# A change to a kernel

A Trainium2 kernel in raw Bass. Each change is traced through the code before it is run; then its result is given, and at the end why.

## The inputs

From the reference program:

~~~python
kernel_name = 'mk_gnn_preln_d1_gnn_r8_5a9f36'
_drawn_inputs = setup_inputs
def setup_inputs(seed: int=0):
    np.random.seed(seed)
    _w = jnp.asarray
    def _rec_inputs():
        import jax
        import jax.numpy as jnp
        _gk = jax.random.key(seed)
        x = -0.000202 + 1 * jax.random.normal(jax.random.fold_in(_gk, 1), (6250, 64), jnp.float32)
        src = jax.random.randint(jax.random.fold_in(_gk, 2), (200000,), 0, 6250, jnp.int32)
        dst = jax.random.randint(jax.random.fold_in(_gk, 3), (200000,), 0, 6250, jnp.int32)
        _o = jnp.argsort(dst, stable=True)
        src = src[_o]
        dst = dst[_o]
        return (x, src, dst)
    x, src, dst = _rec_inputs()
    def _L0_gnn_setup():
        import jax, jax.numpy as jnp
        import numpy as np
        N_NODES = 12500
        N_EDGES = 200000
        D = 64
        def _ngcf_conv(x, W1, W2, src, dst, n_nodes):
            ones = jnp.ones(src.shape[0], dtype=x.dtype)
            deg_out = jnp.clip(jax.ops.segment_sum(ones, src, num_segments=n_nodes), 1.0)
            deg_in = jnp.clip(jax.ops.segment_sum(ones, dst, num_segments=n_nodes), 1.0)
            norm = jax.lax.rsqrt(deg_out[src] * deg_in[dst])
            h_src = x[src]
            h_dst = x[dst]
            msg = (h_src @ W1 + h_src * h_dst @ W2) * norm[:, None]
            agg = jax.ops.segment_sum(msg, dst, num_segments=n_nodes)
            return x @ W1 + agg
        key = jax.random.key(seed)
        ks = jax.random.split(key, 8)
        s = 1.0 / np.sqrt(D)
        return {'x': jax.random.normal(ks[0], (N_NODES, D), dtype=jnp.float32), 'edge_src': jax.random.randint(ks[1], (N_EDGES,), 0, N_NODES, dtype=jnp.int32), 'edge_dst': jax.random.randint(ks[2], (N_EDGES,), 0, N_NODES, dtype=jnp.int32), 'W1_1': jax.random.normal(ks[3], (D, D), dtype=jnp.float32) * s, 'W2_1': jax.random.normal(ks[4], (D, D), dtype=jnp.float32) * s, 'W1_2': jax.random.normal(ks[5], (D, D), dtype=jnp.float32) * s, 'W2_2': jax.random.normal(ks[6], (D, D), dtype=jnp.float32) * s}
    _L0_gnn_all = _L0_gnn_setup()
    _L0_gnn_in = {k: v for k, v in _L0_gnn_all.items() if k in ('W1_1', 'W2_1', 'W1_2', 'W2_2')}
    del _L0_gnn_all
    return {'x': x, 'src': src, 'dst': dst, 'L0_gnn_W1_1': _L0_gnn_in['W1_1'], 'L0_gnn_W2_1': _L0_gnn_in['W2_1'], 'L0_gnn_W1_2': _L0_gnn_in['W1_2'], 'L0_gnn_W2_2': _L0_gnn_in['W2_2']}
def setup_inputs(seed=0):
    import zlib
    import numpy as np
    out = dict(_drawn_inputs(seed))
    spreads = {}
    factors = {}
    for name, (base, spread) in spreads.items():
        noise = np.random.default_rng([zlib.crc32(name.encode()), seed]).standard_normal(out[name].shape)
        drawn = base * np.exp(spread * noise) if base else spread * noise
        out[name] = jnp.asarray(drawn.astype(out[name].dtype))
    for name, factor in factors.items():
        out[name] = (out[name] * factor).astype(out[name].dtype)
    return out
~~~

## The kernel

This version passes the check below. Parts that the changes do not touch are left out, as marked.

~~~python
from contextlib import ExitStack
import concourse.bass as bass
from concourse import mybir
from concourse.alu_op_type import AluOpType as ALU
ACT = mybir.ActivationFunctionType
DT = mybir.dt
F32, I32, U32, I16, U16, U8 = DT.float32, DT.int32, DT.uint32, DT.int16, DT.uint16, DT.uint8
BF16, E4, E5, F32R = DT.bfloat16, DT.float8e4, DT.float8e5, DT.float32r
X_AXIS = mybir.AxisListType.X
N = 6250
E = 200000
D = 64
P = 128
NT = 49
NPAD = NT * P
EPS = 1e-5
HEAD = 522
NHEAD = 3 * P
EROWS = HEAD * (NHEAD + 2)
EPAIRS = HEAD * NHEAD + 2 * P
FAR = 8191
TILES = 25
WIN = P + 1
EC = 1566
EDGE_CUTS = (0, 170, 519, 868, 1217, EC)
NB = 13
BLOCK_TILES = [[0]] + [[2 * n - 1, 2 * n] for n in range(1, NB)]
BLOCK_NODES = [[NT - 1]] + [list(range(4 * (n - 1), 4 * n)) for n in range(1, NB)]
TILE_ID = [TILES - 1] + list(range(TILES - 1))
GROUPS = [P // 2] + [P] * (TILES - 1)
NARROW = [*range(24), NT - 1]
WIDE = range(24, 48)
# ... lines 33 to 39 stand in the diff
L2_ORDER = [11, 12] + list(range(1, 11)) + [0]
PER_BANK = 10
LAG = 10
CHECK = 1563
def slot(t):
    return t if t == NT - 1 else (t & ~3) + 2 * (t & 1) + ((t >> 1) & 1)
def x2_slot(t):
    return 0 if t == NT - 1 else t + 1
def column(hi):
    if hi == NT - 1:
        return hi
    return (hi & ~15) + 4 * (hi & 3) + ((hi >> 2) & 3)
class Line:
    def __init__(self, sem):
        self.sem, self.count, self.steps, self.seen = sem, 0, [], {}
        self.fast = None
    def after(self, *marks):
        for sem, value in marks:
            if self.seen.get(sem.name, 0) < value:
                self.seen[sem.name] = value
                self.steps.append(lambda e, s=sem, v=value: e.wait_ge(s, v))
    def do(self, fn):
        self.count += 1
        self.steps.append(lambda e: fn(e).then_inc(self.sem, 1))
        return (self.sem, self.count)
    def plain(self, fn):
        self.steps.append(fn)
    def dma(self, chan, fn):
        chan.count += 16
        self.steps.append(lambda e: fn(e).then_inc(chan.sem, 16))
        return (chan.sem, chan.count)
    def begin_general(self):
        self.fast, self.steps = self.steps, []
    def run(self, e, flag, flag_mark):
        for step in self.fast:
            step(e)
        e.wait_ge(*flag_mark)
        general = e.value_load(flag, min_val=0, max_val=1)
        with e.If(general):
            for step in self.steps:
                step(e)
def alternate(*parts):
    parts = list(parts)
    while parts:
        parts = [p for p in parts if next(p, parts) is not parts]
class Chan:
    def __init__(self, sem):
        self.sem, self.count = sem, 0
def ngcf_program(nc, x, srcp, headp, dstp, pairs, w11, w21, w12, w22, out):
    ctx = ExitStack()
    sb = lambda name, shape, dt: ctx.enter_context(nc.sbuf_tensor(name, shape, dt))
    sem = lambda name: ctx.enter_context(nc.semaphore(name))
    chan = lambda name: Chan(sem(name))
    spill = nc.dram_tensor("spill", [NB - 3, P, NT * 512], U8).ap()
    keep = nc.dram_tensor("keep", [P, TILES * WIN], I16).ap()
    spill0 = nc.dram_tensor("spill0", [P, NT * P], U8).ap()
    table = [nc.dram_tensor(f"table{i}", [NPAD, D], F32).ap() for i in range(2)]
    PE, DVE, AC, PO, SP = (Line(sem("s_" + n)) for n in ("pe", "dve", "act", "pool", "sp"))
    xx = sb("xx", [P, 25 * P], F32)
    X1_at = nc.sbuf_base
    X1 = sb("X1", [P, len(NARROW) * 384 + len(WIDE) * 512], U8)
    zone_at = nc.sbuf_base
    zone = sb("zone", [P, 2 * NT * 512 + NT * 512], U8)
    code_at = nc.sbuf_base
    code = sb("code", [P, 46080], U8)
    K16 = sb("K16", [P, 4, 2 * P], I16)
    pool_at = nc.sbuf_base
    pool = sb("pool", [P, 9216 + 3 * 4096], U8)
    scratch_at = nc.sbuf_base
    scratch = sb("scratch", [P, 13312], U8)
    l2ring = sb("l2ring", [P, 2, HEAD], I32)
    elring = sb("elring", [P, 4, WIN, 2], I32)
    h1p = sb("h1p", [P, 256], F32)
    rring = sb("rring", [P, 2, WIN], I16)
    krow = sb("krow", [P, 4, WIN], I16)
    room = scratch[:, :].bitcast(I16)
    prep = scratch[:, 0:3072].bitcast(I16).rearrange("p (a b) -> p a b", b=256)
    yl, yh = (scratch[:, o:o + 4096].bitcast(U32).rearrange("p (a b) -> p a b", b=256) for o in (3072, 7168))
    mask = scratch[:, 11264:13312].bitcast(BF16).rearrange("p (a b) -> p a b", b=512)
    identb = sb("identb", [P, P], BF16)
# ... lines 120 to 151 left out
    wide0 = [over(f"wide0_{i}", at, n * P).rearrange("p (t w) -> p t w", w=P)
# ... lines 153 to 161 left out
    S = x1bytes[:, 0:4 * EC].bitcast(I32)
# ... lines 163 to 187 left out
    pk = ctx.enter_context(nc.psum_tensor("pk", [P, 512], F32))
# ... lines 189 to 214 left out
        DVE.do(lambda e, t=t: e.memset(t[0:64, 64:128], 0.0))
# ... lines 216 to 225 left out
    DVE.do(lambda e: e.tensor_scalar(nb1[:, :], g2[:, :], -1.0, 0.5, op0=ALU.mult, op1=ALU.add))
    DVE.after(m_h)
    v_head = DVE.do(lambda e: e.tensor_scalar(headf[:, :], headi[:, :], -1.0, -0.5, op0=ALU.mult, op1=ALU.add))
    v_bias = DVE.do(lambda e: e.tensor_scalar(rb[:, :], g2[:, :], 2.0, None, op0=ALU.add))
    a_beyond, t_found, a_blk, v_base = {}, [], [], []
# ... lines 231 to 233 left out
    def find_blocks():
# ... lines 235 to 240 left out
        t_found.append(m)
        AC.after(m, v_hb)
        a_blk.append(AC.do(lambda e: e.activation(blk[:, :], pk[:, 448:448 + TILES], ACT.Relu, bias=hbias[:, 0:1], scale=0.5)))
    def block_bases():
        DVE.after(a_blk[0])
        v_base.append(DVE.do(lambda e: e.tensor_scalar(base[:, :], blk[:, :], float(HEAD), HEAD / 2.0, op0=ALU.mult, op1=ALU.add)))
# ... lines 247 to 257 left out
    def count_block(s):
# ... lines 259 to 262 left out
        a_off[s] = AC.do(lambda e: e.activation(off[:, s:s + 1], acc2[:, s:s + 1], ACT.Identity,
                                                bias=base[:, s:s + 1], scale=-0.5))
# ... lines 265 to 271 left out
    def rel(s):
# ... lines 273 to 275 left out
        a_rr[s] = AC.do(lambda e: e.activation(rring[:, s % 2, :], elring[:, s % 4, :, 1], ACT.Relu,
                                               bias=rb[:, s:s + 1], scale=-1.0))
    def key_rows(s):
# ... lines 279 to 281 left out
        v_krow[s] = DVE.do(lambda e: e.scalar_tensor_tensor(krow[:, s % 4, :], rring[:, s % 2, :], -8192.0,
                                                            elring[:, s % 4, :, 0], op0=ALU.mult, op1=ALU.add))
# ... lines 284 to 290 left out
    def key_transpose(n):
        PE.after(p_ident)
        if n >= 2:
            PE.after(v_din[0 if n == 2 else n - 1], *v_total)
        for i, s in enumerate(BLOCK_TILES[n]):
            PE.after(v_krow[s])
            t_tr[s] = PE.do(lambda e, i=i, s=s: e.transpose(
                key_bank(n)[:, 64 * i:64 * i + 64].bitcast(BF16), krow[:, s % 4, 0:P].bitcast(BF16), identb[:, :]))
    def block_keys(n):
        return K16[:, n % 4, 0:sum(GROUPS[s] for s in BLOCK_TILES[n])]
    def key_store(n):
        keys = block_keys(n)
        w = keys.shape[-1]
        DVE.after(t_tr[BLOCK_TILES[n][-1]])
        if n >= 4:
            DVE.after(v_prep[n - 4])
        if n >= 1:
            DVE.after(v_mask[n - 1])
        v_key[n] = DVE.do(lambda e: e.tensor_scalar(keys, key_bank(n)[:, 0:w // 2].bitcast(I16), 16384.0, None, op0=ALU.add))
        DVE.after(v_key[n])
        if n >= 2:
            DVE.after(t_din[n - 2])
        m = mask[:, n % 2, 0:2 * w].rearrange("p (g r) -> p g r", r=2)
        bit = m[:, :, 1].bitcast(I16)
        v_bit = DVE.do(lambda e: e.tensor_single_scalar(bit, keys, 0x2000, op=ALU.bitwise_and))
        DVE.do(lambda e: e.tensor_single_scalar(m[:, :, 0], keys, 8192.0, op=ALU.is_lt))
        DVE.after(v_bit)
        v_mask[n] = DVE.do(lambda e: e.tensor_single_scalar(m[:, :, 1], bit, 8192.0, op=ALU.is_equal))
# ... lines 319 to 361 left out
    def edge_powers(i):
# ... lines 363 to 368 left out
        mr = AC.do(lambda e: e.activation(r, m, ACT.Identity, bias=hbias[:, 2:3], scale=-1.0))
        AC.do(lambda e: e.activation(y[:, 1, :], m.bitcast(F32), ACT.Copy, scale=2.0 ** 95))
        AC.after(mr)
        a_power[i] = AC.do(lambda e: e.activation(y[:, 0, :], r.bitcast(F32), ACT.Copy))
    def edge_last(i):
# ... lines 374 to 376 left out
        a_last[i] = AC.do(lambda e: e.activation(edge_words(i)[1][:, :, 8], h, ACT.Relu, bias=hbias[:, 3:4], scale=32.0))
    def edge_values(i):
# ... lines 379 to 382 left out
        v_value[i] = DVE.do(lambda e: e.scalar_tensor_tensor(value.bitcast(F32), dg, -3.0, mh.bitcast(F32), op0=ALU.add, op1=ALU.mult))
# ... lines 384 to 386 left out
        for k, sign in enumerate((-1.0, 1.0)):
            a_value[i] = AC.do(lambda e, k=k, sign=sign: e.activation(yv[:, k, :], value.bitcast(F32), ACT.Relu, scale=sign))
# ... lines 389 to 429 left out
    def inverse_steps(src, dst, t0=0, t1=NT):
# ... lines 431 to 440 left out
        m = DVE.do(lambda e: e.scalar_tensor_tensor(c, c, -0.5, s_, op0=ALU.mult, op1=ALU.mult))
        yield
        DVE.after(m)
        v_inv[0] = DVE.do(lambda e: e.scalar_tensor_tensor(d, c, 1.5, b, op0=ALU.add, op1=ALU.mult))
# ... lines 445 to 452 left out
    total = pk[:, 384:384 + NT]
    def out_histogram():
        AC.after(t_hist[len(EDGE_CUTS) - 2])
        a_hist.append(AC.do(lambda e: e.activation(hist, pb[0][0:64, 0:33], ACT.Copy, scale=16384.0)))
    def out_digits():
# ... lines 458 to 465 left out
        v_digits.append(DVE.do(lambda e: e.tensor_copy(digits, digit)))
        DVE.do(lambda e: e.tensor_reduce(chk[0:64, 17:18], hist, axis=X_AXIS, op=ALU.max))
    t_total, v_total = [], []
    def out_sums():
        PE.after(*v_digits, p_perm)
        for u in range(2):
            m = PE.do(lambda e, u=u: e.matmul(total, perm[:, 64 - 64 * u:192 - 64 * u], digits[:, u, :], start=(u == 0), stop=(u == 1)))
        t_total.append(m)
    def out_degrees():
        DVE.after(*t_total)
        m = DVE.do(lambda e: e.tensor_single_scalar(dout, total, 1.0, op=ALU.max))
        v_total.append(DVE.do(lambda e: e.tensor_reduce(chk[:, 18:19], total, axis=X_AXIS, op=ALU.add)))
# ... lines 478 to 480 left out
    def norm_mean(loaded):
# ... lines 482 to 484 left out
        return DVE.do(lambda e: e.tensor_single_scalar(mean, mean, -1.0 / D, op=ALU.mult))
    def first_means():
# ... lines 487 to 489 left out
        DVE.do(lambda e: e.tensor_single_scalar(mean[:, 0:MEAN], mean[:, 0:MEAN], -1.0 / D, op=ALU.mult))
    def tile_means(tiles):
        AC.after(m_x, p_ident)
        for t in tiles:
            junk = cut(scratch, 3072 + 256 * (t - MEAN), 256, F32)
            a_mean[t] = AC.do(lambda e, t=t, junk=junk: e.activation(junk, xrv[:, t, :], ACT.Copy, scale=-1.0 / D,
# ... lines 496 to 503 left out
    def norm_scale_a():
        DVE.after(*a_sq.values())
        root(var, DVE.do(lambda e: e.tensor_scalar(var, var, 1.0 / D, EPS, op0=ALU.mult, op1=ALU.add)))
# ... lines 507 to 510 left out
    def norm_shift():
        split = lambda t, o: t[:, 0:48].rearrange(o, a=2, b=2)
        DVE.after(*a_mean.values(), *t_found)
# ... lines 514 to 516 left out
        v_shift.append(DVE.do(lambda e: e.tensor_add(hv[:, 48], xrv[:, 48], mean[:, 48:49].to_broadcast([P, D]))))
# ... lines 518 to 527 left out
    def norm_relu(m):
        DVE.after(m)
        n = RELU
        v_h.append(DVE.do(lambda e: e.scalar_tensor_tensor(hv[:, 0:n, :], hv[:, 0:n, :], 0.0, bcast(rstd, range(n)),
                                                           op0=ALU.max, op1=ALU.mult)))
        AC.after(m)
        for q in range(n, NT):
            m = AC.do(lambda e, q=q: e.activation(hv[:, q, :], hv[:, q, :], ACT.Relu, scale=rstd[:, q:q + 1]))
        v_h.append(m)
# ... lines 537 to 539 left out
    def norm_apply(t, m, to):
        AC.after(m)
        AC.do(lambda e: e.activation(to[:, t, :], xrv[:, t, :], ACT.Relu, bias=mean[:, t:t + 1], scale=rstd[:, t:t + 1]))
# ... lines 543 to 546 left out
    def h_transpose(n):
# ... lines 548 to 560 left out
        a_xx0[n] = AC.do(lambda e: e.activation(xx[:, block_cols(n)], bank[:, 0:w], ACT.Copy))
# ... lines 562 to 564 left out
    def first_products(blocks):
# ... lines 566 to 581 left out
        q_done.append(AC.do(lambda e: e.activation(to, bank[:, 0:o], ACT.Copy)))
# ... lines 583 to 599 left out
    def split_input(m_rout):
# ... lines 601 to 611 left out
        for k in range(last + 2):
            if k < last:
# ... lines 614 to 619 left out
                a_hi[k] = AC.do(lambda e, k=k, n=n: e.activation(part(k, 0), F[k % 2](n), ACT.Copy))
            if 0 <= k - 1 < last:
# ... lines 622 to 627 left out
                else:
# ... lines 629 to 632 left out
                    a_mid[q] = AC.do(lambda e, q=q, n=n: e.activation(part(q, 1), R[q % 2](n), ACT.Copy))
# ... lines 634 to 640 left out
    v_prep, v_low, v_high, v_code, t_built, a_built = {}, {}, {}, {}, {}, {}
# ... lines 642 to 650 left out
        ts(P1, 3, 10, AND, SHL)
        yield
        m1 = ts(P2, 0x1C, 5, AND, SHL)
        yield
        ts(KK, 5, 3, SHR, AND)
        yield
        ts(QQ, 11, 0xB, SHR, AND)
        yield
        DVE.after(m1)
        m3 = DVE.do(lambda e: e.scalar_tensor_tensor(c(EL), c(P1), 16256.0, c(P2), op0=ALU.add, op1=ALU.add))
        yield
        ts(EH, 0x780, 1, AND, SHL)
        DVE.after(m3)
        m4 = ts(P2, 0x2000, 6, AND, SHR)
        yield
        DVE.after(m4)
        v_prep[n] = DVE.do(lambda e: e.scalar_tensor_tensor(c(EH), c(EH), 16256.0, c(P2), op0=ALU.add, op1=ALU.add))
    def prepare(n):
        alternate(prepare_steps(n))
    def pick(n, y, which, e_):
        w = sum(GROUPS[s] for s in BLOCK_TILES[n])
        DVE.after(v_prep[n])
        if n:
            DVE.after(v_code[BLOCK_TILES[n - 1][-1]])
        for k in range(4):
            m = DVE.do(lambda e, k=k: e.scalar_tensor_tensor(y[:, k, 0:w], which[:, 0:w], float(k), e_[:, 0:w].bitcast(BF16),
                                                             op0=ALU.is_equal, op1=ALU.mult))
        return m
    def low_values(n):
        v_low[n] = pick(n, yl, KK, EL)
    def high_values(n):
        v_high[n] = pick(n, yh, QQ, EH)
    def columns(s):
        n = 0 if s == 0 else (s + 1) // 2
        o = P * BLOCK_TILES[n].index(s)
        return n, slice(o, o + GROUPS[s]), GROUPS[s]
    def low_word_steps(s, js=range(8)):
        n, c, g = columns(s)
        lo = code_buffer(s)[0]
        if s == 0:
            DVE.after(a_last[4], a_value[4])
        elif s == 1:
            DVE.after(t_built[0])
        elif s == 2:
            DVE.after(t_hist[4])
        elif s >= 3:
            DVE.after(t_built[s - 2])
            if s == 4:
                DVE.after(t_applied[0])
        DVE.after(v_low[n])
        for j in js:
            op, k = (ALU.logical_shift_left, 5 - j) if j <= 5 else (ALU.logical_shift_right, j - 5)
            DVE.do(lambda e, j=j, op=op, k=k: e.tensor_scalar(
                lo[:, 0:g, j:32:8].rearrange("p g k -> p k g"), yl[:, :, c], k, 0x20202020, op0=op, op1=ALU.bitwise_and))
            yield
    def low_words(s, js=range(8)):
        alternate(low_word_steps(s, js))
    def high_words(s):
        n, c, g = columns(s)
        hi = code_buffer(s)[1]
        DVE.after(v_high[n])
        for j in range(4):
            op, k = (ALU.logical_shift_left, 5 - 2 * j) if j <= 2 else (ALU.logical_shift_right, 1)
            nk = 4 if j == 0 else 3
            v_code[s] = DVE.do(lambda e, j=j, op=op, k=k, nk=nk: e.tensor_scalar(
                hi[:, 0:g, j:j + 4 * nk - 3:4].rearrange("p (h g) k -> p h k g", h=2),
                yh[:, 0:nk, c].rearrange("p k (h g) -> p h k g", h=2), k, 0x60606060, op0=op, op1=ALU.bitwise_and))
    def codes(s):
        low_words(s)
        high_words(s)
    bank_use = [0]
    bank_free = {}
    t_applied, m_spill = {}, {}
    def codes_parts(s):
        steps = low_word_steps(s)
        for _ in steps:
            yield
        high_words(s)
        yield
    def a_block(n):
        return Asm if n == 0 else Abuf[n % 2]
    def build_banks(n):
        total = sum(GROUPS[s] for s in BLOCK_TILES[n])
        return [(g0, min(2 * PER_BANK, total - g0)) for g0 in range(0, total, 2 * PER_BANK)]
    def build(n, item):
        g0, ng = item
        b = bank_use[0] % 2
        bank_use[0] += 1
        if b in bank_free:
            PE.after(bank_free[b])
        else:
            PE.after(*a_hist)
        for i in range(ng):
            s, g = BLOCK_TILES[n][(g0 + i) // P], (g0 + i) % P
            lo, hi = code_buffer(s)
            half, c = i // (ng // 2), NT * (i % (ng // 2))
            PE.after(v_code[s])
            f = lambda e, lo=lo, hi=hi, g=g, half=half, c=c: e.matmul(
                pbb[b][:, half, c:c + NT], lo[:, g, :].bitcast(E5), hi[:, g, :].bitcast(E5)[:, 0:NT], start=True, stop=True)
            if i == ng - 1 or g == GROUPS[s] - 1:
                t_built[s] = PE.do(f)
            else:
                PE.plain(f)
        AC.after(t_built[s])
        if n >= 2:
            AC.after(t_applied[n - 2])
        if n >= 3:
            AC.after(m_spill[n - 2])
        o = a_block(n).bitcast(U16)[:, :, g0:g0 + ng].rearrange("p h (b g) -> p b g h", b=2)
        bank_free[b] = AC.do(lambda e: e.activation(
            o, pbb[b][:, :, 0:NT * (ng // 2)].rearrange("p b (g h) -> p b g h", h=NT), ACT.Copy, scale=16384.0))
        a_built[n] = bank_free[b]
    ch_sp = [chan(f"d_sp{i}") for i in range(2)]
    def spill_block(n):
        SP.after(a_built[n])
        m_spill[n] = SP.dma(ch_sp[n % 2], lambda e: e.dma_start(spill[n - 1] if n else spill0,
                                                                a_block(n).rearrange("p h w -> p (h w)")))
    seq = [0]
    t_pair, v_pair, a_wide0 = {}, {}, []
    HI_AT = {column(hi): hi for hi in range(NT)}
    HI_OF = {slot(hi): hi for hi in range(NT)}
    a_t, v_s = {}, {}
    def widen_pair(n, p):
        g = len(PAIRS) * (n - 1) + p
        o, A = wide1[g % 3], a_block(n)[:, PAIRS[p]:PAIRS[p] + 2, :]
        ready = [a_built[n], *([t_pair[g - 3]] if g >= 3 else [])]
        if p in WIDE_BY_DVE:
            DVE.after(*ready)
            v_pair[g] = DVE.do(lambda e: e.tensor_scalar(o, A, 1.0 / 512, None, op0=ALU.mult))
        else:
            AC.after(*ready)
            v_pair[g] = AC.do(lambda e: e.activation(o, A, ACT.Copy, scale=1.0 / 512))
    def widen_first():
# ... lines 784 to 790 stand in the diff
        seq[0] += 1
        bank = acc[k % 2]
        w = P * len(BLOCK_NODES[n])
        A8 = a_block(n).bitcast(E4)
        last = len(NARROW) - 1
        def main(i):
            t = NARROW[i]
            if i == 0:
                PE.after(a_built[n])
                if k >= 2:
                    PE.after(v_s[k - 2])
                else:
                    PE.after(*a_xx0.values(), *q_done)
            PE.after(v_x1[t])
            f = lambda e: e.matmul(bank[:, 0:w], X1v[:, i, 0:128], A8[:, column(HI_OF[t]), 0:w], start=(i == 0), stop=(i == last))
            if i == last:
                t_applied[n] = PE.do(f)
            else:
                PE.plain(f)
        def low(i, half, a=0, b=w):
            PE.plain(lambda e: e.matmul(bank[64 * half:64 * half + 64, a:b], X1v[:, i, 128:192], A8[:, column(HI_OF[NARROW[i]]), a:b],
                                        start=False, stop=False, skip_group_check=True))
        def mains(i):
            main(i)
            main(i + 1)
        def lows(a, b):
            for i in range(a, b - 1, 2):
                low(i, 0)
                low(i + 1, 1)
            if (b - a) % 2:
                low(b - 1, 0, 0, w // 2)
# ... lines 822 to 828 stand in the diff
                PE.after(v_x1[t])
                t_pair[g] = PE.do(lambda e, t=t, moving=moving: e.matmul(bank[:, 0:w], X1f[:, t - WIDE[0], :], moving,
                                                                         start=False, stop=False))
        def end(a):
            PE.after(v_x1[NARROW[last]])
            lows(a, last + 1)
            main(last)
        steps, done, low_done, pairs = [], 0, 0, 0
        for kind in FIRST_PLAN if n == 0 else PLAN:
            if kind == "M":
                steps.append((lambda i=done: mains(i), False))
                done += 2
            elif kind == "L":
                steps.append((lambda a=low_done, b=done: lows(a, b), False))
                low_done = done
            elif kind == "P":
                steps.append((lambda p=pairs: pair(p), False))
                pairs += 1
            elif kind == "E":
                steps.append((lambda a=low_done: end(a), False))
            else:
                steps[-1] = (steps[-1][0], True)
        return k, steps
    v_v, t_lin, v_hp, a_h1, a_xx, t_h1t, v_out, m_out = {}, {}, {}, {}, {}, {}, {}, {}
    ch_o = [chan(f"d_o{i}") for i in range(2)]
    ch_r = [chan(f"d_r{i}") for i in range(2)]
    m_res = {}
    def lin_copy(k, n, layer):
        bank, w, down = acc[k % 2], P * len(BLOCK_NODES[n]), slice(64, 128)
        AC.after(t_applied[n + 100 * layer])
        if k >= 1:
            AC.after(v_s[k - 1])
        a_t[k] = AC.do(lambda e: e.activation(T[down, 0:w], bank[down, 0:w], ACT.Copy))
    def lin_sum_steps(k, n, layer):
        bank, uv = acc[k % 2], UV[k % 2]
        up, down = slice(0, 64), slice(64, 128)
        parts = [(up, down, slice(0, 256)), (down, up, slice(256, 512))] if n else [(down, up, slice(0, P))]
        DVE.after(a_t[k])
        if k >= 2:
            DVE.after(t_lin[k - 2])
        for s_, _, c in parts:
            v_s[k] = DVE.do(lambda e, s_=s_, c=c: e.tensor_add(uv[s_, c], bank[up, c], T[down, c]))
        yield
        DVE.after(v_s[k], a_xx[n] if layer else a_xx0[n])
        for s_, v_, c in parts:
            v_v[k] = DVE.do(lambda e, s_=s_, v_=v_, c=c: e.tensor_mul(uv[v_, c], uv[s_, c], xx[s_, block_cols(n)]))
    def lin_a(k, n, layer):
        lin_copy(k, n, layer)
        alternate(lin_sum_steps(k, n, layer))
    def lin_b(k, n, layer):
        PE.after(v_v[k], m_w, v_wq)
        if k >= 1:
            PE.after(v_hp[k - 1])
        else:
            PE.after(q_done[-2], q_done[-1])
        if layer:
            PE.after(a_xx[L1_ORDER[-1]])
        x0 = block_cols(n).start
        for i in range(len(BLOCK_NODES[n])):
            w = (WA if n and i < 2 else WB)[layer]
            m = PE.do(lambda e, i=i, w=w: e.matmul(pq[:, 64 * i:64 * i + 64], UV[k % 2][:, P * i:P * i + P], w[:, :],
                                                  start=True, stop=True))
        if not layer:
            t_lin[k] = m
        elif n:
            for i in range(2):
                t_lin[k] = PE.do(lambda e, i=i: e.matmul(pq[:, 256 + P * i:256 + P * i + P], xx[:, x0 + P * i:x0 + P * i + P],
                                                         WQ[layer][:, :], start=True, stop=True))
        else:
            t_lin[k] = PE.do(lambda e: e.matmul(pq[:, 256:256 + D], xx[:, x0:x0 + P], WQ[layer][:, D:2 * D], start=True, stop=True))
    def lin_c_steps(k, n, layer):
        tiles = BLOCK_NODES[n]
        nt = len(tiles)
        v3 = lambda t: t[:, 0:D * nt].rearrange("p (t d) -> p t d", d=D)
        DVE.after(t_lin[k], v_rin[n])
        if not layer:
            DVE.after(a_q[n])
        if prev_split[0]:
            DVE.after(prev_split[0])
        m = DVE.do(lambda e: e.scalar_tensor_tensor(v3(tmp), v3(pq[:, 0:256]), 1.0 if layer else 512.0, bcast(rin, tiles), op0=ALU.mult, op1=ALU.mult))
# ... lines 909 to 932 left out
        m = DVE.do(lambda e: e.scalar_tensor_tensor(f, v3(hp), 0.0, bcast(rout, tiles), op0=ALU.max, op1=ALU.mult))
# ... lines 934 to 946 left out
    def lin_d(k, n):
# ... lines 948 to 958 left out
        a_xx[n] = AC.do(lambda e: e.activation(xx[:, block_cols(n)], pq[:, 256:256 + w], ACT.Copy))
# ... lines 960 to 989 left out
    def widen(q):
# ... lines 991 to 996 left out
        ready = [m_load[j, h]] if j >= 2 else [a_built[n]]
        if q >= RING:
            ready.append(t_chunk[q - RING])
# ... lines 1000 to 1004 left out
        a_wide[q] = AC.do(lambda e: e.activation(o[:, BY_DVE:CHUNK, :], A[:, BY_DVE:CHUNK, :], ACT.Copy))
# ... lines 1006 to 1025 left out
    def check_graph():
# ... lines 1027 to 1062 left out
        flag_mark.append(DVE.do(lambda e: e.tensor_single_scalar(flag[:, :], chk[0:1, 5:6], 0.5, op=ALU.is_gt)))
# ... lines 1064 to 1108 left out
    edge_matmuls(2)
    edge_fields(3)
    edge_powers(3)
    edge_values(3)
    tile_means(range(38, 49))
    search(2)
    rel(0)
    search(3)
    edge_last(3)
    rel(1)
    edge_low(3)
    edge_high(3)
    norm_shift()
    key_rows(0)
    key_rows(1)
    first_squares()
    edge_fields(4)
    edge_powers(4)
    edge_values(4)
    rel(2)
    rel(3)
    edge_last(4)
    search(4)
    tile_squares(range(SQUARE, NT))
    edge_matmuls(3, 0, 100)
    key_transpose(0)
    edge_matmuls(3, 100)
    edge_low(4)
    key_rows(2)
    key_rows(3)
    key_transpose(1)
    edge_high(4)
    m_var = first_variances()
    edge_matmuls(4)
    key_store(0)
    prepare(0)
    key_store(1)
    DVE.after(m_var)
    norm_scale_a()
    low_values(0)
    high_values(0)
    rel(4)
    search(5)
    search(6)
    m_scale = inverse(var, rstd)
    norm_relu(m_scale)
    in_degrees(0)
    in_degrees(1)
    key_rows(4)
    rel(5)
    rel(6)
    search(7)
    search(8)
    codes(0)
    prepare(1)
    out_histogram()
    in_clip(0)
    in_clip(1)
    in_root(0)
    in_root(1)
    for n in [*range(1, 13), 0]:
        h_transpose(n)
        if n == 4:
            out_digits()
            out_sums()
            key_rows(5)
            in_scale_b(0)
            in_scale_b(1)
        if n == 10:
            out_degrees()
    key_rows(6)
    for item in build_banks(0):
        build(0, item)
    key_transpose(2)
    low_values(1)
    m_rout = inverse(dout, rout)
    for blocks in ((0, 1), (2, 3), (4, 5), (6, 7), (8, 9), (10, 11), (12,)):
        first_products(blocks)
    high_values(1)
    codes(1)
    splitting = split_input(m_rout)
    next(splitting)
    key_store(2)
    between = [(build, 1, item) for item in build_banks(1)[:6]]
    build(*between.pop(0)[1:])
    woven = codes_parts(2)
    next(woven)
    next(woven)
    for k, _ in enumerate(splitting):
        if between:
            f, *args = between.pop(0)
            f(*args)
        if k == 2:
            in_degrees(2)
        if k == 5:
            in_clip(2)
        if k == 6:
            in_root(2)
        next(woven, None)
    for _ in woven:
        pass
    assert not between
    widen_first()
    def run_steps(n, steps, banks, then):
        for j, (step, build_next) in enumerate(steps):
            step()
            if build_next and banks:
                build(n + 1, banks.pop(0))
            for f in then.get(j, ()):
                f()
        assert not banks
    k, steps = apply_steps(0)
    spill_block(0)
# ... lines 1222 to 1228 stand in the diff
        if n <= NB - 3:
            spill_block(n)
        then = {}
        at = lambda j, f, *a: then.setdefault(j, []).append(lambda: f(*a))
        pk_, pn = prev
        widen_pair(n, 0)
        lin_copy(pk_, pn, 0)
        if n == 1:
            widen_pair(n, 1)
        if n < NB - 1:
            second = BLOCK_TILES[n + 1][1]
            low_words(second)
        if n > 1:
            widen_pair(n, 1)
        if n < NB - 1:
            high_words(second)
        sums_ = lin_sum_steps(pk_, pn, 0)
        next(sums_)
        widen_pair(n, 2)
        alternate(sums_)
        for j, p in WIDEN_AT:
            at(j, widen_pair, n, p)
        if n < NB - 2:
            at(3, in_degrees, n + 2)
            at(9, in_clip, n + 2)
        if n < NB - 3:
            for s in BLOCK_TILES[n + 3]:
                at(4, rel, s)
                at(9, key_rows, s)
        at(9, lin_b, pk_, pn, 0)
        parts = [lin_c_steps(pk_, pn, 0)]
        if n < NB - 2:
            first = BLOCK_TILES[n + 2][0]
            at(11, in_root, n + 2)
            parts.append(prepare_steps(n + 2))
            at(13, low_values, n + 2)
            at(14, high_values, n + 2)
            at(14, low_words, first, range(4))
            at(18, alternate, low_word_steps(first, range(4, 8)), in_scale_steps(n + 2))
            at(18, high_words, first)
        at(9, alternate, *parts)
        at(15, lin_relu, pk_, pn)
        at(18, lin_d, pk_, pn)
        if n + 4 < NB:
            at(6, search, BLOCK_TILES[n + 4][0])
            at(13, search, BLOCK_TILES[n + 4][1])
        if n + 3 < NB:
            at(20, key_transpose, n + 3)
            at(20, key_store, n + 3)
        if n == NB - 2:
            checking = check_graph()
            for j in (6, 9, 14, 20, 20):
                at(j, next, checking)
        if n == NB - 1:
            at(13, load_residual, NB, L2_ORDER[0])
            at(13, load_residual, NB + 1, L2_ORDER[1])
            for j in (13, 20):
                at(j, next, checking)
            for q in range(3):
                at(22, widen, q)
        run_steps(n, steps, build_banks(n + 1) if n < NB - 1 else [], then)
        prev = (k, n)
    widen(3)
    for j, n in enumerate(L2_ORDER):
        k = NB + j
        layer = 1 if j else 0
        lin_a(prev[0], prev[1], layer)
        for c in range(CHUNKS):
            products(CHUNKS * j + c)
            if c == 2:
                lin_b(prev[0], prev[1], layer)
                lin_c(prev[0], prev[1], layer)
                if j and k + 1 < 2 * NB:
                    load_residual(k + 1, L2_ORDER[j + 1])
            if c == 3 and not layer:
                lin_relu(prev[0], prev[1])
            if c == 4 and not layer:
                lin_d(prev[0], prev[1])
            widen(CHUNKS * j + c + RING)
            if j and c == 4:
# ... lines 1309 to 1343 left out
    def transposed(b, src, nt):
# ... lines 1345 to 1351 left out
        AC.do(lambda e: e.activation(gx[:, 512 * b:512 * b + P * nt], pq[:, 0:P * nt], ACT.Copy))
# ... lines 1353 to 1453 left out
    for layer in range(2):
# ... lines 1455 to 1462 left out
        for b in range(NB):
# ... lines 1464 to 1469 left out
            mark = AC.do(lambda e, b=b, r=r, w=w: e.activation(U[r, 0:w], sums[b % 7][r, 0:w], ACT.Copy))
# ... lines 1471 to 1489 left out
            else:
                mark = DVE.do(lambda e, tiles=tiles, v3=v3: e.scalar_tensor_tensor(
                    v3(xf), v3(hp), 0.0, bcast(rout, tiles), op0=ALU.max, op1=ALU.mult))
# ... lines 1493 to 1503 left out
def kernel(**inputs):
# ... lines 1505 to 1509 left out
    srcp[:E] = src
    dstp = np.full((EROWS,), FAR, dst.dtype)
    dstp[:E] = dst
    pairs = np.zeros((EPAIRS, 2), src.dtype)
    pairs[:E, 0] = src
    pairs[:, 1] = FAR
    pairs[:E, 1] = dst
# ... lines 1517 to 1528 left out
~~~

## The check

Each version is built for the chip and then run in the instruction-level simulator with its race detector on. The run must end, and the outputs must be finite and agree with the reference within bounds. A version can fail by a data race, a semaphore race, a deadlock, NaN or inf, wrong values, a read of memory that it has not written, or a refusal by the build. The simulator fills memory that was never written with NaN and refuses most reads of bytes that still belong to an earlier tile.

## Change 1, to the kernel above

~~~diff
--- before.py
+++ after.py
@@ -33,7 +33,7 @@
 PAIRS = [*range(18, 32, 4), *range(32, 48, 2)]
 CHUNK = 7
 PLAN = "MBMMBMBL" "MPBMPBPPBMPBMPBL" "MPBPPBMPBMPBMPBE"
-FIRST_PLAN = "MBMBMBML" "MBMBMBML" "MBMMML" + "P" * 12 + "E"
+FIRST_PLAN = "MMMMMMMML" "MBMBMBMBL" "PBPBPB" + "P" * 9 + "E"
 WIDE_BY_DVE = (1, 2, 4, 5, 7, 8, 10)
 WIDEN_AT = ((6, 3), (8, 4), (9, 5), (10, 6), (12, 7), (14, 8), (17, 9), (18, 10), (19, 11))
 L1_ORDER = list(range(NB))
@@ -784,7 +784,8 @@
         AC.after(a_built[0], *t_found)
         outside, inside = Asm[:, 16:32, :].rearrange("p (a b) w -> p a b w", b=4)[:, :, 2:4, :], Asm[:, 32:48, :]
         AC.do(lambda e: e.activation(wide0[0][:, 0:8, :].rearrange("p (a b) w -> p a b w", b=2), outside, ACT.Copy, scale=1.0 / 512))
-        AC.do(lambda e: e.activation(wide0[0][:, 8:20, :], inside[:, 0:12, :], ACT.Copy, scale=1.0 / 512))
+        DVE.after(a_built[0], *t_found)
+        a_wide0.append(DVE.do(lambda e: e.tensor_scalar(wide0[0][:, 8:20, :], inside[:, 0:12, :], 1.0 / 512, None, op0=ALU.mult)))
         a_wide0.append(AC.do(lambda e: e.activation(wide0[1], inside[:, 12:16, :], ACT.Copy, scale=1.0 / 512)))
     def apply_steps(n):
         k = seq[0]
@@ -822,7 +823,7 @@
                 low(b - 1, 1, w // 2, w)
         def pair(p):
             g = len(PAIRS) * (n - 1) + p
-            PE.after(v_pair[g] if n else a_wide0[0])
+            PE.after(*([v_pair[g]] if n else a_wide0))
             for i in range(2):
                 t = slot(HI_AT[PAIRS[p] + i])
                 moving = wide1[g % 3][:, i, :] if n else wide0[p // 10][:, 2 * (p % 10) + i, :]
@@ -1222,7 +1223,7 @@
     first, second = BLOCK_TILES[2]
     run_steps(0, steps, build_banks(1)[6:], {
         0: [lambda: alternate(prepare_steps(2), in_scale_steps(2)), lambda: low_values(2), lambda: high_values(2), lambda: codes(first)],
-        18: [lambda: key_transpose(3), lambda: key_store(3)]})
+        9: [lambda: key_transpose(3), lambda: key_store(3)]})
     prev = (k, 0)
     for n in L1_ORDER[1:]:
         k, steps = apply_steps(n)
~~~

### Trace

1. The hunks in order.
- `FIRST_PLAN`: a new step order for block 0; it moves the `build(1, ...)` calls (banks `pbb`, `Abuf[1]`) and the step indices.
- `widen_first`: the copy into `wide0[0][:, 8:20, :]` moves from ScalarE to VectorE; `a_wide0` gains a `s_dve` mark.
- `pair`: TensorE waits for both marks of `a_wide0`.
- `run_steps(0, ...)`: `key_transpose(3)` and `key_store(3)` move from step 18 to step 9; they touch `key_bank(3)`, `K16` slot 3, `mask` slot 1.

2. Plan counts. Old: 12 M, 8 B, 12 P; the steps are M0-3, L4, M5-8, L9, M10-13, L14, P15-26, E27. New: M0-7, L8, M9-12, L13, P14-25, E26, with 12 M, 3+9 = 12 P and 4+3 = 7 B. Block 1 has 256 groups, `build_banks(1)` gives 13 items (g0 = 0, 20, ..., 240), and `[6:]` holds 7 (g0 = 120 to 240). Seven B use all seven, so `assert not banks` holds; the old eighth B did nothing under `build_next and banks`. The builds now follow steps 9, 10, 11, 12, 14, 15, 16. `lows(0,16)`, `lows(16,24)` and `end(24)` cover every index, and `main(0)` with `start=True` remains first.

3. The moved widening. The same form, `tensor_scalar(o, A, 1.0 / 512, None, op0=ALU.mult)`, stands in `widen_pair` with a source from `a_block`, on SBUF operands. The read of `Asm` is ordered by `DVE.after(a_built[0], *t_found)`. The reader `pair` waits for the VectorE mark and for the last ScalarE mark, which follows the first copy in the ScalarE queue; the Trainium skill (PSUM — Partial Sum Buffer) states that this queue is strict FIFO.

4. Does the overlay `wide0` hold bytes still in use? Its placement (lines 153 to 161) is left out. ScalarE had earlier waits of its own; VectorE has already waited for `t_built[0]`, `t_hist[4]`, `a_last[4]`, `a_value[4]`, `a_hist`-dependent digits and the split marks. Both engines carry the same two named waits, and the printed lines show no other user.

5. Order at step 9. `run_steps` issues `step()`, then `build(1, g0=120)`, then the `then` calls. TensorE: M9, build g0=120 (groups 120-127 of tile 1, 128-139 of tile 2, waiting on `v_code[1]`, `v_code[2]`, both issued before `widen_first`), then `key_transpose(3)`. That waits on `v_din[2]`, `v_total`, `v_krow[5]`, `v_krow[6]`, all issued earlier on VectorE.

6. Can `codes(first)` close a cycle? `first = 3`, and `low_word_steps(3)` calls `DVE.after(t_built[1])` at step 0. At that time `t_built[1]` exists from the item g0=100 (`i == ng - 1`), which covers tile 1 only up to group 119. The build g0=120 reads `lo[:, 120:128]` and `hi[:, 120:128]` of `code_buffer(1)` and only afterwards sets the final `t_built[1]`. The wait on `t_built[s - 2]` suggests tile 3 reuses the buffer of tile 1, yet tile 3 writes groups 0 to 127 with the stale mark.

7. Test of step 6 against the old order. In the old plan step 0 was "MB": the build g0=120 ran before the `then` calls, so `t_built[1]` was the mark at `g == GROUPS[s] - 1`, group 127, when `codes(3)` read it. In the new plan step 0 has no B. `codes(3)` therefore captures the mark of g0=100, and the build g0=120 is issued nine steps later, with only `PE.after(v_code[1])`, `v_code[2]` and `bank_free`.

8. Does tile 3 share the buffer of tile 1? `code_buffer` is left out. The printed slices give the size: `lo` is 128×32 words = 16384 B, `hi` 13 to 16 words wide; `code` has 46080 B = 2 × 23040 = 2 × (16384 + 128×13×4 = 6656). Two buffers fit exactly, which agrees with `elif s >= 3: DVE.after(t_built[s - 2])` guarding reuse by parity.

9. Is there any other edge? VectorE waits at step 0 on `v_key`/`v_prep` marks of its own, root marks and `t_built[1]` of g0=100. None follows the build g0=120. In the other direction, TensorE's M1 to M9 wait on `v_x1[t]`, issued before `codes(3)`. The VectorE writes to groups 120-127 and the matmul reads of these groups are unordered either way.

10. Remaining place. `key_store(3)` waits on `t_tr[6]`, `v_mask[2]`, `t_din[1]`, all issued before; no cycle arises. `codes(3)` waits only on an earlier mark, so no deadlock.

11. Weighing. The unordered write of tile 3 codes over the unread groups 120-127 of tile 1 has no ordering on any schedule, and comes before the wrong values it could cause. The race detector is expected to report it first.

Verdict before the run: it fails with a data race (chance of passing: 6 in 100).

### Result

The version failed with a data race.

~~~text
RaceCondition: Single-core race (core 0)
WRITE(code) without proper synchronization with prior op READ(code) which is PE instruction #1926, but this WRITE is only synchronized with PE instructions through #1891.
Prior Instruction I-6688 :  PE Matmult wait:S[s_act]>=170 out=[dt.float32@pbb0_set:[[1024, 128], [1, 49]]] in=[dt.float8e5@code_set+22624:[[46080, 128], [1, 49]], dt.float8e5@code_set+15360:[[46080, 128], [1, 128]]] start_tensor_calc=True stop_tensor_calc=True tile_size=(128, 128) tile_position=(0, 0) 
Current Instruction I-2754 : DVE TensorScalarPtr wait:S[s_dve]>=275 out=[dt.uint32@code_set:[[11520, 128], [8, 4], [32, 128]]] in=[dt.uint32@scratch_set+768:[[3328, 128], [256, 4], [1, 128]], 5, 538976288] op0=AluOpType.logical_shift_left reverse0=False op1=AluOpType.bitwise_and reverse1=False apply_transpose=False is_tensor_scalar_addr=False is_scalar_tensor_tensor=False is_tensor_tensor_scan=False negate_second_output=False  update:S[s_dve]++1
~~~

## Trying a fix

Steps 6 and 7 found it. Byte 15360 of `code` is 120 × 128, so PE #1926 reads group 120 of tile 1. DVE I-2754, the j = 0 write of `codes(first)`, is synchronized only through PE #1891. The repair restores the B to step 0.

~~~diff
--- before.py
+++ after.py
@@ -34,5 +34,5 @@
 CHUNK = 7
 PLAN = "MBMMBMBL" "MPBMPBPPBMPBMPBL" "MPBPPBMPBMPBMPBE"
-FIRST_PLAN = "MMMMMMMML" "MBMBMBMBL" "PBPBPB" + "P" * 9 + "E"
+FIRST_PLAN = "MBMMMMMMML" "MBMBMBMBL" "PBPB" + "P" * 10 + "E"
 WIDE_BY_DVE = (1, 2, 4, 5, 7, 8, 10)
 WIDEN_AT = ((6, 3), (8, 4), (9, 5), (10, 6), (12, 7), (14, 8), (17, 9), (18, 10), (19, 11))
~~~

The item g0=120 is now issued before `codes(first)`, so `t_built[1]` marks group 127. Builds follow steps 0, 9 to 12, 14 and 15: seven items. The plan keeps 12 M, 12 P and all step numbers. The wait cannot close a cycle, since that build needs only `v_code[1]`, `v_code[2]` and an earlier bank copy. The left-out placement of `wide0` remains a risk, though its VectorE write precedes the reported one in the queue. Chance of passing: 87 in 100.

The patched version passed the check.

The run confirms that a B in step 0 restores the wait's cover; the patched version was not run on a chip. It cures the fault. Given up is the start of block 0 without a build in step 0. The forecast's "needs only" holds for the build's own waits; `mains(0)`, with its waits, stands ahead of it on TensorE. The run shows no race at `wide0`, whose placement stays left out.

## Why change 1 failed

By the code, `DVE.after(t_built[s - 2])` takes whatever mark the table holds when the call is traced, not the last mark that the tile will ever get. A build that is traced later is not covered, although it reads the same tile. In the old plan the B in step 0 protected these lines.

The Trainium skill (Trainium Architecture — The Big Picture) states that engines synchronize only through semaphores. On a chip the matmuls could therefore read tile 3's codes for groups 120 to 127, which would give wrong values (not run).

The trace in hindsight. Steps 6 and 7 decided it.

Step 2 is false in "Old: 12 M, 8 B" and "the old eighth B did nothing": the old plan has 3+3+1 = 7 B, and all seven built an item.

Step 8 inferred the shared buffer although `code_buffer` is left out. The message confirms the sharing at offset 0 and agrees with 13-word `hi` rows.

Step 4 rested on the left-out placement of `wide0`, and step 9 partly on left-out waits. The patched version keeps the VectorE widening and the step 9 key calls, so those doubts close in the simulator only.

To carry over. When a change moves the calls that overwrite a mark table such as `t_built`, work out for each wait which entry it captures at trace time. Check that the entry covers the last reader of the buffer being reused, or that another wait orders that reader before the reuse.
